# A change to a kernel

A Trainium2 kernel in Tile for eight cores. Each change is traced through the code before it is run; then its result is given, and at the end why.

## The reference

~~~python
import numpy as np
import jax
import jax.numpy as jnp
def _softmax(x, axis=-1):
    return jax.nn.softmax(x, axis=axis)
def _gelu(x):
    return jax.nn.gelu(x, approximate=True)
def _silu(x):
    return jax.nn.silu(x)
def _sigmoid(x):
    return jax.nn.sigmoid(x)
def _layernorm(x, axis=-1, eps=1e-5):
    m = jnp.mean(x, axis=axis, keepdims=True)
    v = jnp.var(x, axis=axis, keepdims=True)
    return (x - m) / jnp.sqrt(v + eps)
def _scatter_add(tgt, idx, src, axis=0):
    return tgt.at[idx].add(src)
def _segment_sum(src, seg, n):
    return jax.ops.segment_sum(src, seg, n)
kernel_name = 'mk_rec_standalone_d1_rec_572006'
def setup_float32(seed: int = 0):
    np.random.seed(seed)
    _w = jnp.asarray
    def _rec_inputs():
        import jax
        import jax.numpy as jnp
        _rk = jax.random.key(0)
        r_x = -0.000520686 + 1.00062 * jax.random.normal(jax.random.fold_in(_rk, 1), (1024, 512), jnp.float32)
        return r_x
    r_x = _rec_inputs()
    def _L0_rec_setup():
        import jax, jax.numpy as jnp
        import numpy as np
        FEATURE_SIZE = 512
        MODEL_SIZE = 512
        EMBEDDING_SIZE = 64
        BATCH = 4096
        key = jax.random.key(0)
        k_x, k_w, k_lw, k_lb = jax.random.split(key, 4)
        x = jax.random.normal(k_x, (BATCH, FEATURE_SIZE), dtype=jnp.float32)
        weight = jax.random.uniform(k_w, (EMBEDDING_SIZE, FEATURE_SIZE, MODEL_SIZE), dtype=jnp.float32)
        bound = 1.0 / np.sqrt(FEATURE_SIZE)
        lin_w = jax.random.uniform(k_lw, (MODEL_SIZE, FEATURE_SIZE), dtype=jnp.float32, minval=-bound, maxval=bound)
        lin_b = jax.random.uniform(k_lb, (MODEL_SIZE,), dtype=jnp.float32, minval=-bound, maxval=bound)
        return {'x': x, 'weight': weight, 'lin_w': lin_w, 'lin_b': lin_b}
    _L0_rec_all = _L0_rec_setup()
    _L0_rec_in = {k: v for k, v in _L0_rec_all.items() if k in ('weight', 'lin_w', 'lin_b', )}
    del _L0_rec_all
    return {
        "r_x": r_x,
        "L0_rec_weight": _L0_rec_in["weight"],
        "L0_rec_lin_w": _L0_rec_in["lin_w"],
        "L0_rec_lin_b": _L0_rec_in["lin_b"],
    }
def reference_float32(r_x, L0_rec_weight, L0_rec_lin_w, L0_rec_lin_b):
    import jax
    import jax.numpy as jnp
    def _L0_rec_ref(x, weight, lin_w, lin_b):
        import jax, jax.numpy as jnp
        import numpy as np
        FEATURE_SIZE = 512
        MODEL_SIZE = 512
        EMBEDDING_SIZE = 64
        BATCH = 4096
        out_lin = x @ lin_w.T + lin_b
        xv = jnp.einsum('bf,efm->bem', x, weight)
        zp = jnp.einsum('bf,efm->bem', jnp.square(x), jnp.square(weight))
        interaction = 0.5 * jnp.sum(jnp.square(xv) - zp, axis=1)
        return out_lin + interaction
    y = _L0_rec_ref(r_x, L0_rec_weight, L0_rec_lin_w, L0_rec_lin_b)
    return y
def setup_inputs():
    return {k: jnp.asarray(v).astype(jnp.bfloat16) for k, v in setup_float32(0).items()}
def reference(**inputs):
    out = reference_float32(**{k: v.astype(jnp.float32) for k, v in inputs.items()})
    return jax.tree.map(lambda v: v.astype(jnp.bfloat16), out)
~~~

## The kernel

This version passes the check below. Lines that stand in the diff are not repeated here, as marked.

~~~python
from concourse import mybir
from concourse.masks import make_identity
BF = mybir.dt.bfloat16
F32 = mybir.dt.float32
ALU = mybir.AluOpType
ACTF = mybir.ActivationFunctionType
ENG = mybir.EngineType
M = 64
E = 64
# ... lines 10 to 20 stand in the diff
        "L0_rec_weight": (None, None, ax),
        "L0_rec_lin_w": (ax, None),
        "L0_rec_lin_b": (ax,),
    }
def kernel(tc, ins, outs):
    nc = tc.nc
    x, w, lw, lb = (ins[k] for k in ("r_x", "L0_rec_weight", "L0_rec_lin_w", "L0_rec_lin_b"))
    out = outs[0]
# ... lines 29 to 38 stand in the diff
        ident = cp.tile([128, 128], BF, name="ident")
        half = cp.tile([128, 128], BF, name="half")
        zt = cp.tile([128, 256], BF, name="zt")
        xb = [cp.tile([128, 512], BF, name=f"xb{t}") for t in range(NB)]
        wt = [cp.tile([128, EC, 4, M], BF, name=f"wt{k}") for k in range(NC)]
        tw = [[cp.tile([128, EC, 2, M], BF, name=f"tw{g}_{i}") for i in range(4)] for g in range(len(WP))]
        lwn = cp.tile([M, 512], BF, name="lwn")
        bias = cp.tile([128, M], BF, name="bias")
        xT = [cp.tile([128, 4, 128], BF, name=f"xT{t}") for t in range(NB)]
        x2T = [cp.tile([128, 4, 128], BF, name=f"x2T{t}") for t in range(NB)]
# ... lines 49 to 58 stand in the diff
        res = cp.tile([128, NB, M], BF, name="res")
        every = cp.tile([128, NB, 8, M], BF, name="every")
        lz = pp1.tile([128, NB, M], F32, name="lz")
        tiny = cp.tile([128, 1], F32, name="tiny")
        V = nc.vector
        xv = x.rearrange("(t p) f -> t p f", p=128)
        def load_w(k, a, b):
            nc.sync.dma_start(
                out=wt[k][:, a:b].rearrange("p e c m -> p e (c m)"),
                in_=w[k * EC + a:k * EC + b].rearrange("e (p c) m -> p e (c m)", c=4),
            )
# ... lines 70 to 75 stand in the diff
            load_w(0, 2, 4)
            load_x(1)
            load_w(0, 4, 8)
            load_w(1, 0, EC)
            load_w(2, 0, EC)
            load_x(2)
            load_x(3)
            for k in range(3, NC):
                load_w(k, 0, EC)
            for t in range(4, NB):
# ... lines 86 to 156 stand in the diff
            for c in range(4):
                nc.tensor.transpose(pt[:, c], xb[t][:].rearrange("b (p c) -> b c p", c=4)[:, c, :], ident[:])
            if t == 0:
                V.tensor_copy(xT[t][:, 0:2], pt[:, 0:2])
# ... lines 161 to 224 stand in the diff
            square(t, ps[:], clk["pe"] + 1052 + LAT)
        def sums_x(i, eng):
# ... lines 227 to 246 stand in the diff
            S1, S2, S3, S4 = sx[i]
            st = [{} for _ in WP]
            def bank(g, nm):
                st[g][nm] = pp.tile([128, EC, M], F32, name="mm")
            def prod(g, nm, lhs, lc, rhs, rc, first):
                ps = st[g][nm]
                for c in range(2):
                    nc.tensor.matmul(
                        ps[:], lhs[:, lc + c, :], rhs[:, :, rc + c, :], start=first and c == 0, stop=c == 1,
                        skip_group_check=True,
                    )
            def snap(g, bk, nm):
                st[g][nm] = mp.tile([128, EC, M], F32, name="snap")
                st[g][nm + "t"] = act_now(
                    478, clk["pe"] + 526 + LAT, lambda: nc.scalar.copy(st[g][nm][:], st[g][bk][:])
                )
            def combine(g, bk, nm, t):
                c = mp.tile([128, EC, M], BF, name="cm")
                end = dve_now(
# ... lines 266 to 276 stand in the diff
                for f in late:
# ... lines 278 to 284 stand in the diff
                snap(g, "A", "a")
                step()
            for g in G:
                bank(g, "B")
                prod(g, "B", S3, 0, tw[g][2], 0, True)
                step()
            for g in G:
                prod(g, "A", S2, 0, tw[g][1], 0, False)
                snap(g, "A", "b")
                step()
            bank(0, "C")
            prod(0, "C", xT[t1], 2, wt[WP[0][0]], 2, True)
            step()
            late.append(lambda: combine(0, "C", "a", t1))
            for g in G:
                prod(g, "A", S1, 0, tw[g][0], 0, False)
                snap(g, "A", "u")
                step()
            bank(1, "C")
            prod(1, "C", xT[t1], 2, wt[WP[1][0]], 2, True)
            late.append(lambda: combine(0, "B", "u", t2))
            step()
            for g in G:
                prod(g, "A", S4, 0, wt[WP[g][1]], 2, False)
                square(t1, st[g]["A"][:], clk["pe"] + 526 + LAT)
                late.append((lambda: combine(1, "B", "u", t2)) if g == 0 else (lambda: combine(1, "C", "a", t1)))
                step()
            for g in G:
# ... lines 313 to 370 stand in the diff
                    r["r"][:], r["h"][:].rearrange("p e m -> p m e"), axis=mybir.AxisListType.X, op=ALU.add
                )
            def scale():
# ... lines 374 to 381 stand in the diff
            cc.remote_dma_broadcast_einops(ev, res[:, a:b], remote_sem=sem, repeat="R p t f -> S p t R f")
            cc.wait_inc(sem, 16, acquire=[ev])
            nc.sync.dma_start(out=ov[:, a:b, :], in_=ev.rearrange("p t r m -> p t (r m)"))
        def finish(cc, sem, a, b):
            V.tensor_add(res[:, a:b], r2[:, a:b], lz[:, a:b])
            send(cc, sem, a, b)
        with tc.manual_schedule(engines={ENG.PE, ENG.Activation, ENG.DVE, ENG.Pool, ENG.SP}):
            loads()
            nc.scalar.activation(tiny[:], zt[:, 0:1], ACTF.Square)
            nc.scalar.dma_start(out=lwn[:], in_=lw[:, :])
            nc.scalar.dma_start(out=bias[:], in_=lb[None, :].to_broadcast([128, M]))
            def warm(n):
                for _ in range(n):
                    nc.tensor.matmul(
                        lz[:].rearrange("p t m -> p (t m)")[:, 0:256], zt[:, 0:128], zt[:], start=True, stop=True
                    )
            warm(9)
            transpose_x(0)
            ps = pp.tile([128, EC, M], F32, name="mm")
            warm(2)
            mms(0, 0, ps[:, 0:2], 0, 2)
            mms(0, 0, ps[:, 2:4], 2, 4)
            transpose_x(1)
            mms(0, 0, ps[:, 4:8], 4, 8)
            clk["pe"] = 14100.0
            square(0, ps[:], clk["pe"] + LAT)
            std(1, 0)
            tick(1000)
            def stds(i, ks):
                for k in ks:
                    for t in (2 * i, 2 * i + 1):
                        std(t, k)
                        tick(1052)
            def lin_transpose():
                psl = pp.tile([128, 512], F32, name="mm")
                pl = psl[:].bitcast(BF)[:, 0:4 * M].rearrange("p (c m) -> p c m", c=4)
                for c in range(4):
                    nc.tensor.transpose(
                        pl[:, c], lwn[:].rearrange("m (p c) -> m c p", c=4)[:, c, :], ident[0:M, 0:M]
# ... lines 421 to 427 stand in the diff
            tick(1052)
            transpose_x(3)
            tick(264)
# ... lines 431 to 450 stand in the diff
                room[0] = 900.0
# ... lines 452 to 467 stand in the diff
                ps0 = pp.tile([128, EC, M], F32, name="mm")
                mms(t2, 0, ps0[:])
                act_now(478, clk["pe"] + 1052 + LAT, lambda: nc.scalar.activation(sq0[:], ps0[:], ACTF.Square))
                tick(1052)
                if True:
                    count = [0]
                    def skinny():
                        u = count[0]
                        count[0] += 1
                        if u >= NB:
                            return
                        clk["pe"] += 264
                        for c in range(4):
                            nc.tensor.matmul(lz[:, u], xT[u][:, c, :], lwT[:, c, :], start=c == 0, stop=False)
                        for c in range(4):
                            nc.tensor.matmul(lz[:, u], x2T[u][:, c, :], s2[:, c, :], start=False, stop=c == 3)
                    def send_part(sem, a, b):
                        assert all(d == 3 for d in done[a:b]), done
                        finish(cc, cc.sems[sem], a, b)
# ... lines 487 to 497 stand in the diff
                        tick(1052)
# ... lines 499 to 510 stand in the diff
                        for n, p in enumerate(parts):
# ... lines 512 to 518 stand in the diff
                        end = act_now(
                            478, clk["pe"] + 1052 + LAT,
                            lambda: nc.scalar.activation(sq[k - 1][:], ps[:], ACTF.Square),
# ... lines 522 to 529 stand in the diff
                    for a in (0, 4):
                        ps = pp.tile([128, EC, M], F32, name="mm")
                        mms(t2, 3, ps[:, a:a + 4], a, a + 4)
                        nc.scalar.activation(sq[2][:, a:a + 4], ps[:, a:a + 4], ACTF.Square)
                        if a == 0:
                            fin_sum(0, [h6[:, e] for e in range(4)])
                            V.tensor_add(res[:, t1], pre[:, 0], fin[0])
                            send(cc, cc.sems[2], t1, t2)
                    parts = [accb[:, e] for e in range(4)] + [sq[1][:, e] for e in range(8)]
                    parts += [h01[:, e] for e in range(4)] + [sq[2][:, e] for e in range(8)]
                    fin_sum(1, parts)
                    V.tensor_add(res[:, t2], pre[:, 1], fin[1])
                    send(cc, cc.sems[3], t2, NB)
~~~

## The check

Each version is built for the chip and then run in the instruction-level simulator with its race detector on. The run must end, and the outputs must be finite and agree with the reference within bounds. A version can fail by a data race, a semaphore race, a deadlock, NaN or inf, wrong values, a read of memory that it has not written, or a refusal by the build. The simulator fills memory that was never written with NaN and refuses most reads of bytes that still belong to an earlier tile. Tile gives a tile its slot at its first write; tiles of one tag take their slots in the order in which the code first writes them, while other ready work may be reordered; a deadlock over slots is found when the kernel is built. The race detector takes semaphore waits and drains, with what follows from them, as order. Queue order serves between TensorE's matmuls and transposes, except in the row-tile case below; on another engine it does not order a compute instruction's write after an earlier compute instruction's read, whatever the distance. It also counts as data races, when nothing orders them, two engines on one PSUM bank and 32-partition quadrant, reads included; two matmuls from different row tiles of one tiling mode into one bank and quadrant; and two Pool instructions in which different Q7 cores both read or both write the same 16 partitions, the cores being counted from each operand's start partition. A wait on an engine's compute instruction covers its earlier compute instructions. Most reads of SBUF or PSUM bytes last written under another tensor's name are refused, padding included.

## Change 1, to the kernel above

~~~diff
--- before.py
+++ after.py
@@ -10,11 +10,9 @@
 NB = 8
 EC = 8
 NC = E // EC
-WP = ((4, 5), (6, 7))
-POOL_W = (4, 5, 6, 7)
-POOL_SQ = (5, 6, 7)
-ACT_W = (0, 1, 2, 3, 4)
-DVE_W = (0, 1, 2, 3)
+WP = ((4, 5), (6, 7), (2, 3))
+THIRD = ()
+W_READY = (13500, 15700, 17300, 19700, 21300, 22900, 24500, 26100)
 def input_shard_spec():
     ax = ("core_a", "core_b", "hbm")
     return {
@@ -29,10 +27,9 @@
     with (
         tc.sbuf_pool(name="const", bufs=1) as cp,
         tc.sbuf_pool(name="work", bufs=4) as wp,
-        tc.sbuf_pool(name="squares", bufs=16) as sp,
-        tc.sbuf_pool(name="mid", bufs=8) as mp,
-        tc.sbuf_pool(name="w2", bufs=2) as qp,
-        tc.sbuf_pool(name="held", bufs=4) as hp,
+        tc.sbuf_pool(name="squares", bufs=10) as gp,
+        tc.sbuf_pool(name="mid", bufs=6) as mp,
+        tc.sbuf_pool(name="w2", bufs=4) as qp,
         tc.psum_pool(name="ps", bufs=7) as pp,
         tc.psum_pool(name="ps1", bufs=1) as pp1,
     ):
@@ -49,10 +46,9 @@
         sx = [[cp.tile([128, 2, 128], BF, name=f"sx{i}_{j}") for j in range(4)] for i in range(NB // 2)]
         lwT = cp.tile([128, 4, M], BF, name="lwT")
         s2 = cp.tile([128, 4, M], BF, name="s2")
-        wacc = cp.tile([128, 4 * M], F32, name="wacc")
-        waccp = cp.tile([128, 4 * M], F32, name="waccp")
+        wacc = [cp.tile([128, 4, 4 * M], F32, name=f"wacc{i}") for i in range(2)]
         sq0 = cp.tile([128, EC, M], BF, name="sq0")
-        qd = [cp.tile([128, EC, M], BF, name=f"qd{i}") for i in range(NB)]
+        qd = cp.tile([128, EC, M], BF, name="qd")
         xp = [cp.tile([128, 4, 128], BF, name=f"xp{t}") for t in range(NB // 2)]
         accb = cp.tile([128, 4, M], BF, name="accb")
         r2 = cp.tile([128, NB, M], F32, name="r2")
@@ -70,6 +66,8 @@
         def load_x(t):
             nc.sync.dma_start(out=xb[t][:], in_=xv[t])
         V.memset(zt[:], 0.0)
+        for a in wacc:
+            V.memset(a[:], 0.0)
         def loads():
             load_x(0)
             load_w(0, 0, 2)
@@ -86,71 +84,81 @@
                 load_x(t)
         make_identity(nc, ident[:])
         nc.gpsimd.tensor_scalar_mul(half[:], ident[:], 0.5)
-        clk = {"pe": 11800.0, "dve": 11800.0, "act": 11800.0}
+        clk = {"pe": 11800.0, "dve": 11800.0, "act": 11800.0, "pool": 12300.0}
         chains = []
         later = []
         room = [450.0]
         LAT = 200.0
         DEP = 127.0
+        class Chain:
+            def __init__(self, ops, ready, gate, prio):
+                self.ops, self.ready, self.gate, self.prio = list(ops), ready, gate, prio
+            def one(self):
+                eng, cost, fn, *more = self.ops.pop(0)
+                start = max(clk[eng], self.ready)
+                fn()
+                clk[eng] = start + cost
+                gap = more[0] if more else DEP if self.ops and self.ops[0][0] == eng else LAT
+                self.ready = clk[eng] + gap
+                if not self.ops and self in chains:
+                    chains.remove(self)
         def push(ops, ready=None, gate=None, prio=5):
-            ch = [clk["pe"] if ready is None else ready, list(ops), gate, prio]
+            ch = Chain(ops, clk["pe"] if ready is None else ready, gate, prio)
             chains.append(ch)
             return ch
         def force(ch):
-            while ch[1]:
-                cost, fn = ch[1].pop(0)
-                start = max(clk["dve"], ch[0])
-                fn()
-                clk["dve"] = start + cost
-                ch[0] = clk["dve"] + DEP
-            if ch in chains:
-                chains.remove(ch)
+            while ch.ops:
+                ch.one()
+        def now(eng, run, cost, ready, fn):
+            run(ready)
+            fn()
+            clk[eng] = max(clk[eng], ready) + cost
+            return clk[eng]
         def dve_now(cost, ready, fn):
-            run_dve(ready)
-            fn()
-            clk["dve"] = max(clk["dve"], ready) + cost
-            return clk["dve"]
+            return now("dve", lambda u: run_chains("dve", u), cost, ready, fn)
         def act_now(cost, ready, fn):
-            run_act(ready)
-            fn()
-            clk["act"] = max(clk["act"], ready) + cost
-            return clk["act"]
-        def run_dve(until):
-            while chains:
-                ok = [ch for ch in chains if ch[2] is None or ch[2]()]
-                if not ok:
-                    return
-                hit = [ch for ch in ok if ch[0] <= clk["dve"]]
-                ch = min(hit, key=lambda c: c[3]) if hit else min(ok, key=lambda c: c[0])
-                start = max(clk["dve"], ch[0])
-                if start >= until:
-                    return
-                cost, fn = ch[1].pop(0)
-                fn()
-                clk["dve"] = start + cost
-                ch[0] = clk["dve"] + DEP
-                if not ch[1]:
-                    chains.remove(ch)
+            return now("act", run_act, cost, ready, fn)
+        def run_chains(eng, until):
+            while True:
+                ok = [c for c in chains if c.ops[0][0] == eng and (c.gate is None or c.gate())]
+                hit = [c for c in ok if c.ready <= clk[eng]]
+                if hit:
+                    ch = min(hit, key=lambda c: c.prio)
+                elif ok:
+                    ch = min(ok, key=lambda c: c.ready)
+                if not ok or max(clk[eng], ch.ready) >= until:
+                    if until > 1e8 or not spare(eng, until):
+                        return
+                    continue
+                ch.one()
+        def spare(eng, until):
+            if eng == "pool":
+                return until > clk[eng] and w_half(eng)
+            return False
         def run_act(until):
             while True:
                 it = min(later, key=lambda c: c[0]) if later else None
                 start = max(clk["act"], it[0]) if it else until
                 if start < until:
                     later.remove(it)
-                    clk["act"] = start + it[1]
-                    it[2](clk["act"])
-                elif not (until - clk["act"] > room[0] and until < 1e8 and act_extra()):
+                    clk["act"] = start + 520
+                    it[1]("act", clk["act"])
+                elif not (until - clk["act"] > room[0] and until < 1e8 and w_half("act")):
                     return
         def tick(dt):
             clk["pe"] += dt
             run_act(clk["pe"])
-            run_dve(clk["pe"])
+            run_chains("dve", clk["pe"])
+            run_chains("pool", clk["pe"])
         def drain():
             while later or chains:
-                n = len(later) + sum(len(c[1]) for c in chains)
+                n = len(later) + sum(len(c.ops) for c in chains)
                 run_act(1e9)
-                run_dve(1e9)
-                assert n > len(later) + sum(len(c[1]) for c in chains)
+                run_chains("dve", 1e9)
+                run_chains("pool", 1e9)
+                assert n > len(later) + sum(len(c.ops) for c in chains)
+        def dma_add(out_ap, in_ap, ns=728):
+            return ("pool", 540, lambda: nc.gpsimd.dma_start(out=out_ap, in_=in_ap, accum_op=ALU.add), ns + 1300)
         def transpose_x(t):
             ps = pp.tile([128, 512], F32, name="mm")
             pt = ps[:].bitcast(BF)[:, 0:512].rearrange("p (c b) -> p c b", c=4)
@@ -161,64 +169,77 @@
                 V.tensor_copy(xT[t][:, 2:4], pt[:, 2:4])
             else:
                 dve_now(331, clk["pe"] + LAT, lambda: V.tensor_copy(xT[t][:], pt))
-            nc.gpsimd.tensor_mul(x2T[t][:], xT[t][:], xT[t][:])
+            xsq(t, 12300 if t < 2 else clk["pe"] + 1000)
+        def xsq(t, ready):
+            x2c.append(push([("pool", 1107, lambda: nc.gpsimd.tensor_mul(x2T[t][:], xT[t][:], xT[t][:]))], ready, None, 7))
+        x2c = []
         def transpose_x_by_dma(t):
-            nc.gpsimd.tensor_copy(xp[t - 4][:], xb[t][:].rearrange("b (p c) -> b c p", c=4))
-            nc.sync.dma_start_transpose(out=xT[t][:], in_=xp[t - 4][:].rearrange("b c p -> b (c p)"))
+            def f():
+                nc.gpsimd.tensor_copy(xp[t - 4][:], xb[t][:].rearrange("b (p c) -> b c p", c=4))
+                nc.sync.dma_start_transpose(out=xT[t][:], in_=xp[t - 4][:].rearrange("b c p -> b (c p)"))
+            return ("pool", 571, f, 2600)
         pend = {t: [] for t in range(NB)}
-        seen = set()
+        first = {}
+        run = []
+        ran = []
+        done = [0] * NB
         def mms(t, k, dst, a=0, b=EC):
             for c in range(4):
                 nc.tensor.matmul(dst, xT[t][:, c, :], wt[k][:, a:b, c, :], start=c == 0, stop=c == 3)
-        done = [0] * NB
-        quad = {}
-        run = []
-        ran = []
-        def quad_ap(t):
-            return qd[t][:]
-        def add_square(t, ap, ready):
-            p = pend[t]
-            p.append(ap)
-            if t == NB - 2 and t in seen:
-                prev = run[-1] if run else quad_ap(t)
-                def more(prev=prev):
-                    V.tensor_add(nxt[:], prev, ap)
+        class Group:
+            def __init__(self):
+                self.tile = gp.tile([128, 4, EC, M], BF, name="g")
+                self.given = self.filled = 0
+        def slot(t):
+            if not pend[t] or pend[t][-1].given == 4:
+                pend[t].append(Group())
+            g = pend[t][-1]
+            g.given += 1
+            return g, g.tile[:, g.given - 1]
+        def mark(t):
+            done[t] += 1
+        def squared(t, place, ready):
+            group, ap = place
+            if t == NB - 2 and group is not pend[t][0]:
+                prev = run[-1] if run else qd[:]
                 nxt = mp.tile([128, EC, M], BF, name="s")
                 run.append(nxt[:])
                 n = len(run)
                 push(
-                    [(335, lambda: (more(), ran.append(n)))], ready + LAT,
+                    [("dve", 335, lambda: (V.tensor_add(nxt[:], prev, ap), ran.append(n)))], ready + LAT,
                     lambda: done[t] == 1 and len(ran) == n - 1, 1,
                 )
                 return
-            if len(p) < 4:
+            group.filled += 1
+            if group.filled < 4:
                 return
-            s = [None, None, None]
-            def pair(i):
-                def f():
-                    s[i] = mp.tile([128, EC, M], BF, name="s")
-                    V.tensor_add(s[i][:], p[2 * i], p[2 * i + 1])
-                return f
-            def both():
-                if t in quad:
-                    s[2] = mp.tile([128, EC, M], BF, name="s")
-                else:
-                    quad[t] = s[2] = qd[t]
-                V.tensor_add(s[2][:], s[0][:], s[1][:])
-                done[t] += 1
-            pend[t] = []
-            ops = [(335, pair(0)), (335, pair(1)), (335, both)]
-            if t in seen:
-                push(ops + final_ops(t, s), ready + LAT)
+            g = group.tile
+            halve = dma_add(g[:, 0:2], g[:, 2:4])
+            if t == NB - 2:
+                push([halve, ("dve", 335, lambda: (V.tensor_add(qd[:], g[:, 0], g[:, 1]), mark(t)))], ready + LAT, None, 1)
             elif t == NB - 1:
-                push(ops + [(202, lambda: V.tensor_add(accb[:], s[2][:, 0:4], s[2][:, 4:8]))], ready + LAT)
+                s = mp.tile([128, EC, M], BF, name="s")
+                push([
+                    halve,
+                    ("dve", 335, lambda: V.tensor_add(s[:], g[:, 0], g[:, 1])),
+                    ("dve", 202, lambda: (V.tensor_add(accb[:], s[:, 0:4], s[:, 4:8]), mark(t))),
+                ], ready + LAT, None, 2)
+            elif t not in first:
+                first[t] = g, push([halve], ready + LAT)
             else:
-                push(ops, ready + LAT)
-            seen.add(t)
-        def square(t, src, ready, cost=478):
-            sq = sp.tile([128, EC, M], BF, name="sq")
-            end = act_now(cost, ready, lambda: nc.scalar.activation(sq[:], src, ACTF.Square))
-            add_square(t, sq[:], end)
+                g1, ch = first[t]
+                s = [None]
+                def both():
+                    s[0] = mp.tile([128, EC, M], BF, name="s")
+                    V.tensor_add(s[0][:], g1[:, 0], g1[:, 1])
+                push(
+                    [halve, dma_add(g1[:, 0:2], g[:, 0:2]), ("dve", 335, both)] + final_ops(t, s),
+                    max(ready + LAT, ch.ready), lambda: not ch.ops, 4,
+                )
+        def square(t, src, ready):
+            sq = slot(t)
+            end = act_now(478, ready, lambda: nc.scalar.activation(sq[1], src, ACTF.Square))
+            squared(t, sq, end)
         def std(t, k):
             ps = pp.tile([128, EC, M], F32, name="mm")
             mms(t, k, ps[:])
@@ -227,20 +248,22 @@
             a1, a2 = xT[2 * i], xT[2 * i + 1]
             S1, S2, S3, S4 = sx[i]
             return [
-                (202, lambda: eng.tensor_add(S1[:], a2[:, 0:2], a2[:, 2:4])),
-                (202, lambda: eng.tensor_sub(S3[:], a1[:, 0:2], a2[:, 0:2])),
-                (202, lambda: eng.tensor_sub(S2[:], S1[:], a1[:, 0:2])),
-                (202, lambda: eng.tensor_sub(S4[:], a1[:, 2:4], S2[:])),
+                (eng[0], eng[1], lambda: eng[2].tensor_add(S1[:], a2[:, 0:2], a2[:, 2:4])),
+                (eng[0], eng[1], lambda: eng[2].tensor_sub(S3[:], a1[:, 0:2], a2[:, 0:2])),
+                (eng[0], eng[1], lambda: eng[2].tensor_sub(S2[:], S1[:], a1[:, 0:2])),
+                (eng[0], eng[1], lambda: eng[2].tensor_sub(S4[:], a1[:, 2:4], S2[:])),
             ]
+        DV = ("dve", 202, nc.vector)
+        PL = ("pool", 623, nc.gpsimd)
         def sums_w(g):
             ka, kb = WP[g]
             T1, T2, T3, T4 = tw[g]
             b1, b2 = wt[ka], wt[kb]
             return [
-                (602, lambda: V.tensor_sub(T1[:], b2[:, :, 0:2], b1[:, :, 0:2])),
-                (602, lambda: V.tensor_sub(T3[:], b2[:, :, 2:4], b2[:, :, 0:2])),
-                (602, lambda: V.tensor_sub(T2[:], b2[:, :, 2:4], T1[:])),
-                (602, lambda: V.tensor_sub(T4[:], b1[:, :, 2:4], T2[:])),
+                ("dve", 602, lambda: V.tensor_sub(T1[:], b2[:, :, 0:2], b1[:, :, 0:2])),
+                ("dve", 602, lambda: V.tensor_sub(T3[:], b2[:, :, 2:4], b2[:, :, 0:2])),
+                ("dve", 602, lambda: V.tensor_sub(T2[:], b2[:, :, 2:4], T1[:])),
+                ("dve", 602, lambda: V.tensor_sub(T4[:], b1[:, :, 2:4], T2[:])),
             ]
         def block(i, on_step):
             t1, t2 = 2 * i, 2 * i + 1
@@ -266,11 +289,14 @@
                     602, max(st[g][nm + "t"], clk["pe"]) + LAT,
                     lambda: V.tensor_add(c[:], st[g][bk][:], st[g][nm][:]),
                 )
-                def sq_of(e):
-                    sq = sp.tile([128, EC, M], BF, name="sq")
-                    nc.scalar.activation(sq[:], c[:], ACTF.Square)
-                    add_square(t, sq[:], e)
-                later.append([end + LAT, 520, sq_of])
+                sq = slot(t)
+                def sq_of(eng, e):
+                    if eng == "act":
+                        nc.scalar.activation(sq[1], c[:], ACTF.Square)
+                    else:
+                        V.tensor_mul(sq[1], c[:], c[:])
+                    squared(t, sq, e)
+                later.append([end + LAT, sq_of])
             late = []
             def step():
                 tick(526)
@@ -278,7 +304,7 @@
                     f()
                 late.clear()
                 on_step()
-            G = range(len(WP))
+            G = range(2)
             for g in G:
                 bank(g, "A")
                 prod(g, "A", xT[t1], 0, wt[WP[g][0]], 0, True)
@@ -313,58 +339,36 @@
                 prod(g, "B", xT[t2], 2, tw[g][3], 0, False)
                 late.append(lambda g=g: combine(g, "B", "b", t2))
                 step()
-        def wsum_ops(k, q, eng, wa, first):
-            h = qp.tile([128, 4, 4 * M], BF, name="wh" + ("v" if eng is V else "p"))
-            h2 = qp.tile([128, 2, 4 * M], BF, name="wh2" + ("v" if eng is V else "p"))
-            ops = [
-                (602, lambda: eng.tensor_add(h[:], q[0][:], q[1][:])),
-                (335, lambda: eng.tensor_add(h2[:], h[:, 0:2], h[:, 2:4])),
-            ]
-            if first:
-                return ops + [(335, lambda: eng.tensor_add(wa[:], h2[:, 0], h2[:, 1]))]
-            h3 = qp.tile([128, 4 * M], BF, name="wh3" + ("v" if eng is V else "p"))
-            return ops + [
-                (202, lambda: eng.tensor_add(h3[:], h2[:, 0], h2[:, 1])),
-                (335, lambda: eng.tensor_add(wa[:], wa[:], h3[:])),
-            ]
-        def pool_wsq(k):
-            wk = wt[k][:].rearrange("p e c m -> p e (c m)")
-            q = [wp.tile([128, 4, 4 * M], BF, name="wqp") for _ in range(2)]
-            for j in range(2):
-                nc.gpsimd.tensor_mul(q[j][:], wk[:, 4 * j:4 * j + 4], wk[:, 4 * j:4 * j + 4])
-            pool_sum(k, q)
-        def pool_sum(k, q):
-            for _, f in wsum_ops(k, q, nc.gpsimd, waccp, k == POOL_SQ[0]):
-                f()
-        act_q = [(k, j) for k in ACT_W for j in range(2)]
-        wsd = [0, 0]
-        def act_extra():
-            if not act_q or clk["act"] < (13500, 15700, 17300, 19700, 21300)[act_q[0][0]]:
+        halves_left = [(k, j) for k in range(NC) for j in range(2)]
+        wq = {}
+        w_done = [0]
+        def w_half(eng):
+            if not halves_left or clk[eng] < W_READY[halves_left[0][0]]:
                 return False
-            k, j = act_q.pop(0)
+            k, j = halves_left.pop(0)
             if j == 0:
-                act_extra.q = [(hp if k in POOL_W else wp).tile([128, 4, 4 * M], BF, name="wq") for _ in range(2)]
-            wk = wt[k][:].rearrange("p e c m -> p e (c m)")
-            nc.scalar.activation(act_extra.q[j][:], wk[:, 4 * j:4 * j + 4], ACTF.Square)
-            clk["act"] += 947
-            end = clk["act"]
-            if j == 1 and k in DVE_W:
-                ops = wsum_ops(k, act_extra.q, V, wacc, k == DVE_W[0])
-                ops[-1] = (335, lambda f=ops[-1][1]: (f(), wsd.__setitem__(0, wsd[0] + 1)))
-                n = DVE_W.index(k)
-                push(ops, end + LAT, lambda: wsd[0] == n)
-            elif j == 1:
-                pool_sum(k, act_extra.q)
-                wsd[1] += 1
+                wq[k] = qp.tile([128, EC, 4 * M], BF, name="wq"), []
+            q, ends = wq[k]
+            wk = wt[k][:].rearrange("p e c m -> p e (c m)")[:, 4 * j:4 * j + 4]
+            if eng == "act":
+                nc.scalar.activation(q[:, 4 * j:4 * j + 4], wk, ACTF.Square)
+                clk[eng] += 947
+            else:
+                nc.gpsimd.tensor_mul(q[:, 4 * j:4 * j + 4], wk, wk)
+                clk[eng] += 2073
+            ends.append(clk[eng])
+            if j == 1:
+                push([
+                    dma_add(q[:, 0:4], q[:, 4:8]),
+                    dma_add(wacc[k % 2][:], q[:, 0:4], 1456),
+                    ("pool", 0, lambda: w_done.__setitem__(0, w_done[0] + 1)),
+                ], max(ends) + LAT, lambda: w_done[0] >= k - 1, 3)
             return True
         def final_ops(t, s):
             r = {}
-            def eight():
-                r["e"] = mp.tile([128, EC, M], BF, name="s")
-                V.tensor_add(r["e"][:], s[2][:], quad[t][:])
             def halves():
                 r["h"] = wp.tile([128, 4, M], BF, name="h")
-                V.tensor_add(r["h"][:], r["e"][:, 0:4], r["e"][:, 4:8])
+                V.tensor_add(r["h"][:], s[0][:, 0:4], s[0][:, 4:8])
             def red():
                 r["r"] = wp.tile([128, M], F32, name="r")
                 V.tensor_reduce(
@@ -374,8 +378,8 @@
                 V.scalar_tensor_tensor(
                     out=r2[:, t], in0=r["r"][:], scalar=0.5, in1=bias[:], op0=ALU.mult, op1=ALU.add
                 )
-                done[t] += 1
-            return [(335, eight), (202, halves), (335, red), (135, scale)]
+                done[t] = 3
+            return [("dve", 202, halves), ("dve", 335, red), ("dve", 135, scale)]
         ov = out.rearrange("(t p) n -> p t n", p=128)
         def send(cc, sem, a, b):
             ev = every[:, a:b]
@@ -421,7 +425,7 @@
                     )
                 dve_now(198, clk["pe"] + LAT, lambda: V.tensor_copy(lwT[:], pl))
             stds(0, (1, 2))
-            push(sums_x(0, V))
+            sx0 = push(sums_x(0, DV))
             transpose_x(2)
             tick(264)
             std(0, 3)
@@ -431,20 +435,10 @@
             std(1, 3)
             tick(1052)
             lin_transpose()
-            push(sums_w(0), 22800, None, 2)
-            push(sums_w(1), 26000, None, 2)
-            push(sums_x(1, V), 25000)
-            for k in POOL_SQ:
-                pool_wsq(k)
-                if k == 5:
-                    for t in range(4, NB):
-                        transpose_x_by_dma(t)
-                if k == 6:
-                    for t in range(4, NB):
-                        nc.gpsimd.tensor_mul(x2T[t][:], xT[t][:], xT[t][:])
-                    for f in (2, 3):
-                        for _, g in sums_x(f, nc.gpsimd):
-                            g()
+            tws = [push(sums_w(0), 22800, None, 2), push(sums_w(1), 26000, None, 2)]
+            sx1 = push(sums_x(1, DV), 25000)
+            xch = [push([transpose_x_by_dma(t)], 28500 + 100 * t, None, 1) for t in range(4, NB)]
+            sums = {}
             def nothing():
                 pass
             def plain_block(i):
@@ -452,16 +446,28 @@
                 block(i, nothing)
                 room[0] = 450.0
             stds(1, range(4))
+            for ch in [sx0, *tws]:
+                force(ch)
+            plain_block(0)
+            for ch in xch:
+                force(ch)
+            for t in range(4, NB):
+                xsq(t, clk["pe"])
+            sx2, sx3 = push(sums_x(2, PL), None, None, 2), push(sums_x(3, PL), None, None, 2)
+            stds(2, range(4))
+            force(sx1)
+            plain_block(1)
             with tc.collective(replica_groups=[list(range(8))], shared_outs=[every[:]], sems=4) as cc:
-                plain_block(0)
-                stds(2, range(4))
-                plain_block(1)
-                wsm = qp.tile([128, 4 * M], F32, name="wsm")
+                force(sx2)
+                plain_block(2)
+                assert not halves_left
+                w2a, w2b = wacc[0], wacc[1]
                 wsc = push([
-                    (335, lambda: V.tensor_add(wsm[:], wacc[:], waccp[:])),
-                    (202, lambda: V.tensor_scalar_mul(s2[:].rearrange("p c m -> p (c m)"), wsm[:], -0.5)),
-                ], clk["pe"] + 4000, lambda: wsd == [len(DVE_W), 1])
-                plain_block(2)
+                    dma_add(w2a[:], w2b[:], 2912),
+                    dma_add(w2a[:, 0:2], w2a[:, 2:4], 1456),
+                    ("dve", 335, lambda: V.tensor_add(w2a[:, 0], w2a[:, 0], w2a[:, 1])),
+                    ("dve", 202, lambda: V.tensor_scalar_mul(s2[:].rearrange("p c m -> p (c m)"), w2a[:, 0], -0.5)),
+                ], None, lambda: w_done[0] == NC, 0)
                 i, t1, t2 = 3, 6, 7
                 std(t1, 0)
                 tick(1052)
@@ -487,11 +493,12 @@
                     def on_step():
                         skinny()
                         if count[0] == 5:
-                            push([(290, lambda: send_part(0, 0, 4))], clk["pe"] + 300, lambda: min(done[0:4]) == 3)
+                            push([("dve", 290, lambda: send_part(0, 0, 4))], clk["pe"] + 300, lambda: min(done[0:4]) == 3)
                         if count[0] == 8:
-                            push([(203, lambda: send_part(1, 4, 6))], clk["pe"] + 300, lambda: min(done[4:6]) == 3)
-                    assert wsd == [len(DVE_W), 1], wsd
-                    force(wsc)
+                            push([("dve", 203, lambda: send_part(1, 4, 6))], clk["pe"] + 300, lambda: min(done[4:6]) == 3)
+                    assert w_done[0] == NC, (w_done, halves_left)
+                    for ch in [wsc, sx3, *x2c]:
+                        force(ch)
                     block(i, on_step)
                     for k in (1, 2, 3):
                         std(t1, k)
@@ -499,12 +506,12 @@
                     fin_b = pp.tile([128, 512], F32, name="mm")
                     fin = [fin_b[:, M * j:M * j + M] for j in range(2)]
                     pre = wp.tile([128, 2, M], F32, name="pre")
-                    push([(203, lambda: V.tensor_add(
+                    push([("dve", 203, lambda: V.tensor_add(
                         pre[:], lz[:, t1:NB], bias[:].unsqueeze(1).to_broadcast([128, 2, M])
                     ))])
                     h6 = wp.tile([128, 4, M], BF, name="h")
                     push(
-                        [(202, lambda: V.tensor_add(h6[:], run[3][:, 0:4], run[3][:, 4:8]))],
+                        [("dve", 202, lambda: V.tensor_add(h6[:], run[3][:, 0:4], run[3][:, 4:8]))],
                         clk["pe"] + 1300, lambda: len(ran) == 4, 1,
                     )
                     def fin_sum(j, parts):
@@ -512,7 +519,7 @@
                             nc.tensor.matmul(fin[j], half[:], p, start=n == 0, stop=n == len(parts) - 1)
                     s01 = mp.tile([128, EC, M], BF, name="s")
                     h01 = wp.tile([128, 4, M], BF, name="h")
-                    sq = [sp.tile([128, EC, M], BF, name="sq") for _ in range(3)]
+                    sq = [wp.tile([128, EC, M], BF, name="sq") for _ in range(3)]
                     for k in (1, 2):
                         ps = pp.tile([128, EC, M], F32, name="mm")
                         mms(t2, k, ps[:])
@@ -522,8 +529,8 @@
                         )
                         if k == 1:
                             push([
-                                (335, lambda: V.tensor_add(s01[:], sq0[:], sq[0][:])),
-                                (202, lambda: V.tensor_add(h01[:], s01[:, 0:4], s01[:, 4:8])),
+                                ("dve", 335, lambda: V.tensor_add(s01[:], sq0[:], sq[0][:])),
+                                ("dve", 202, lambda: V.tensor_add(h01[:], s01[:, 0:4], s01[:, 4:8])),
                             ], end + LAT, None, 2)
                         tick(1052)
                     drain()
~~~

### Trace

1. Hunks in order.
- Constants: `WP` gains (2, 3); `THIRD` and `W_READY` are new.
- Pools: `squares` gets 10 buffers, `mid` 6, `w2` 4; `held` goes.
- `wacc` becomes two F32 [128,4,256] tiles and `qd` one tile. V memsets `wacc`.
- Scheduler: `Chain`, a "pool" clock, `spare`, and `dma_add` (accumulating DMA issued from Pool).
- Transposes: `x2T` squares and DMA transposes become chains.
- Squares land in [128,4,8,64] groups of tag "g", summed by `dma_add`.
- `sums_x` is tagged by engine. `sq_of` writes a group quarter.
- `w_half` lets ACT or Pool square half a weight tile into `wq`, summed into `wacc[k % 2]`.
- Main order: forced chains, the collective opening after block 1, a new `wsc`, and `sq` moved to `wp`.

2. Space, in bytes per partition.
- Const: ident, half, zt 1024; xb 8192; wt 32768; tw 24576 counting the third group; lwn 1024; bias 128; xT, x2T and sx 8192 each; lwT and s2 1024; wacc 8192; sq0 and qd 2048; xp 4096; accb 512; r2 2048; res 1024; every 8192; tiny 4. Total 119428.
- Work: (512+256+512+1024)×4 = 9216. Groups: 4096×10 = 40960. Mid: (2048+1024+1024)×6 = 24576. w2: 4096×4 = 16384.
- Sum 210564, against about 208 KiB. It fits by about 2200. `tw2_*` is never written.

3. Is `accum_op=ALU.add` legal from Pool, SBUF to SBUF? The Trainium skill's DMA page ties per-element accumulation to SWDGE, the GpSimd queue, and casts too. `dma_add(wacc[k % 2][:], q[:, 0:4], 1456)` both casts (bf16 to F32) and accumulates; the engine is right for each. The page does not discuss the two in one DMA, nor forbid it. Shapes: wacc [4,256], q[:,0:4] [4,256]; g[:,0:2] and g[:,2:4] are both [2,8,64]. No destination repeats an element, and sources do not overlap destinations.

4. Do accumulating DMAs race? The same page warns that nothing holds the destination bytes between an accumulate's read and its write, so a wait on the earlier DMA is needed. Here both name the same Tile tiles: k=0 then k=2 write `wacc[0]`, a tracked write-after-write, and g[:,0:2] is read by V after the DMA. `manual_schedule` fixes order, and no line switches off generated waits. The chain gaps (`ns + 1300`) are estimates that only decide order; the generated waits do not rest on them.

5. Are destinations written first? `V.memset(a[:], 0.0)` covers both wacc tiles whole. g[:,0:4] is filled by four squares before `halve`, guarded by `if group.filled < 4: return`. When `first[t]` exists, `halve` on the second group and `dma_add(g1[:, 0:2], g[:, 0:2])` follow the gate `not ch.ops`, so g1's own halving is emitted before. `both` then adds g1[:,0] and g1[:,1]: all eight squares once each.

6. Token t=6. `std(t1, 0)` gives one square; block 3 gives four, so group 0 fills with three of these and the fourth opens group 1; k=1,2,3 follow. Four `run` steps result, n=1..4, the first from `qd`, gated on `done[t] == 1`, which `mark` sets after qd's write. `h6` reads `run[3]` under `len(ran) == 4`. Total 8 squares. Consistent.

7. Token t=7. Block 3 gives four, one group, folded to s then accb. The other four are sq0, sq[0], sq[1], sq[2]; `parts` uses accb, sq[1], h01 (sq0+sq[0]) and sq[2]. `drain()` precedes the reads, so accb is written. Good.

8. Moved writers. sx0 and tws are forced before block 0, sx1 before block 1, sx2 before block 2, sx3 and x2c before block 3. DMA transposes xch are forced before `stds(2, ...)`, which reads xT[4]. s2 is forced through `wsc` before `skinny` reads it. x2T for t=4..7 is pushed after xch. `G = range(2)` keeps the unwritten tw[2] unread.

9. `wsc` arithmetic: w2a += w2b, rows 0:2 += 2:4, row 0 += row 1, times -0.5. All eight k are in, even k in one tile and odd in the other. `assert w_done[0] == NC` comes before forcing. Values match 0.5·Σ(w²) subtracted.

10. Could slots of "g" deadlock? Groups in first-write order: t0a, t1a, t2a, t3a, t0b, t1b, t4a, t5a, t2b, t3b make 10. The eleventh (t4b or t5b) arrives in block 2. Clock estimate: block 0 ends near 38 µs (14 steps of 526), block 1 near 54, block 2 starts there. t0's chain, `halve`, add, `both`, needs about 5 µs after block 0, so its readers are emitted about 10 µs earlier. Total groups 12+2+1 = 15, each later one finding two freed pairs. This closes.

11. Could "wq" with 4 slots deadlock? wq[4] first write is at clock 21300 or later. Chain 0 starts near 16000; its second DMA, the last reader, is emitted 540+2028 later, near 18600. The gate `w_done[0] >= k - 1` allows two chains in flight, 540+2028+540+2756, near 5.9 µs a pair. First writes of wq[5], [6], [7] come not before 22.9, 24.5, 26.1 µs.

12. If ACT took a slot before Pool had issued the release, ACT would wait. One cycle would be Pool writing wq[k] ahead of chain k-4. `spare` is reached only when no pool chain can start before `until`, and pool chains of prio 3 precede prio 7 squares. The estimate does not give a cycle, though it is not exact; this stays the weakest place.

13. Scheduler loops. In `run_chains`, `ch` is unset only when `ok` is empty, and `not ok` short-circuits. `one` removes an emptied chain, so `ops[0]` never meets an empty list. `spare` stops when `w_half` is false. `drain` at 1e9 returns through `until > 1e8`, and gated chains progress: `first` chains, then seconds, then sends at `done` 3.

14. "mid" at 6: eight combines per block write "cm" on DVE, read by `sq_of` on ACT. ACT takes about 8×478+8×520 = 7984 in 7364, a small lag, so outstanding cm tiles stay few. "sq" in wp needs 3 of 4 slots; "h" tiles are read soon after writing.

15. Pool and PSUM: all Pool operands are SBUF from partition 0, so cores match partitions. No PSUM bank use is added. bf16 rounding depth of the token squares' sums is unchanged: pair, both, eight, halves before, and three adds plus halves now. DMA transposes are forced before the collective opens.

16. Weighing: no certain fault appears. The riskiest new access is the casting accumulate into `wacc`, closed by the full memset and tracked dependences. Left over are slot order of `wq` and a builder rule for cast plus accumulate. The forecast is a pass.

Verdict before the run: it passes the check (chance of passing: 70 in 100).

### Result

The version passed the check.

## Why change 1 passed

A near version failed with a data race:

~~~text
   bass_rust.RaceCondition: Serialization hazard on a cycle of cores: each core sends the next a remote DMA, all can be in flight at once, and on each core one crossbar transpose can be in flight together with the DMA that arrives and the one it sends.
   core 0 > core 1: I-427 (complete once core 1's semaphore $255 >= 10); core 1's transpose I-435 (complete once core 1's semaphore $114 >= 48)
   core 1 > core 0: I-427 (complete once core 0's semaphore $255 >= 4); core 0's transpose I-435 (complete once core 0's semaphore $114 >= 48)
~~~

From that version to this one:

~~~diff
--- before.py
+++ after.py
@@ -447,16 +447,16 @@
                 room[0] = 450.0
             stds(1, range(4))
+            for ch in [sx0, *tws]:
+                force(ch)
+            plain_block(0)
+            for ch in xch:
+                force(ch)
+            for t in range(4, NB):
+                xsq(t, clk["pe"])
+            sx2, sx3 = push(sums_x(2, PL), None, None, 2), push(sums_x(3, PL), None, None, 2)
+            stds(2, range(4))
+            force(sx1)
+            plain_block(1)
             with tc.collective(replica_groups=[list(range(8))], shared_outs=[every[:]], sems=4) as cc:
-                for ch in [sx0, *tws]:
-                    force(ch)
-                plain_block(0)
-                for ch in xch:
-                    force(ch)
-                for t in range(4, NB):
-                    xsq(t, clk["pe"])
-                sx2, sx3 = push(sums_x(2, PL), None, None, 2), push(sums_x(3, PL), None, None, 2)
-                stds(2, range(4))
-                force(sx1)
-                plain_block(1)
                 force(sx2)
                 plain_block(2)
~~~

The place where the near version broke is the crossbar transposes against the collective's remote traffic. The change turns the four `nc.sync.dma_start_transpose(...)` calls into chains `xch`, forced after `plain_block(0)`. The passing version runs `for ch in xch: force(ch)`, then `stds(2, range(4))` and `plain_block(1)`, and only afterwards opens `with tc.collective(replica_groups=[list(range(8))], shared_outs=[every[:]], sems=4) as cc:`.

The near version differs only in opening the collective before `plain_block(0)`, so the transposes still left in `xch` at that point, I-435 by its number among them, are issued inside it. Its run reports a "Serialization hazard on a cycle of cores": the remote send I-427 in each direction between core 0 and core 1 can be in flight with transpose I-435. I-427 precedes I-435 in number, while every `send` stands in the code after the forced `xch`, so it is likely the collective's opening ready signal rather than a data `send`; the message calls it a remote DMA and does not name the source line.

The rule is in the message and in the Trainium skill's page on debugging hangs: the hazard exists when, on each core of a cycle of writes, one transpose can be in flight with the write that arrives and the one it sends; the page adds that the writes count even if they only raise a semaphore. With the opening after the transposes, the detector accepts the order; which wait orders them is not printed.

On a chip. No chip run of this version is shown, and a pass in the simulator leaves that open.

The trace in hindsight. The forecast was right. Step 15 decided it, in one sentence: "DMA transposes are forced before the collective opens." It names neither the remote-write hazard nor the line that matters, and step 16 ranks the casting accumulate as riskiest instead.

Step 14 is false in its counts: "ACT takes about 8×478+8×520 = 7984" miscounts. `block` has six `snap` and two `square` at 478, and six `combine` squares at 520: 3824 + 3120 = 6944, which is below the 7364 of the block's 14 steps, so "a small lag" does not follow either. "eight combines per block" is also false; the code has six.

Steps 10 to 12 rest on clock estimates. The result settles the slot doubts on "g" and "wq", and that the build takes the casting accumulate.

To carry over. When a change moves crossbar transposes or the opening of a collective, check that every transpose is kept apart from the collective's remote writes, sent and arriving, semaphore signals included; ordering it merely before the first data send is not enough.
